# A change to a kernel

A Trainium2 kernel in raw Bass. Each change is traced through the code before it is run; then its result is given, and at the end why.

## The inputs

From the reference program:

~~~python
kernel_name = 'mk_xattn_seq_d1_seqx_r4_dbc7b7'
~~~

The reference program's inputs, by name, type and shape:

~~~text
x: float32 [16, 128, 320]
ctx_2048: float32 [16, 128, 512]
L0_xattn_to_q_w: float32 [320, 320]
L0_xattn_to_k_w: float32 [512, 320]
L0_xattn_to_v_w: float32 [512, 320]
L0_xattn_to_k_object_w: float32 [512, 320]
L0_xattn_to_v_object_w: float32 [512, 320]
L0_xattn_to_k_others_w: float32 [512, 320]
L0_xattn_to_v_others_w: float32 [512, 320]
L0_xattn_to_k_ip_w: float32 [512, 320]
L0_xattn_to_v_ip_w: float32 [512, 320]
L0_xattn_to_out_w: float32 [320, 320]
L0_xattn_to_out_b: float32 [320]
~~~

## The kernel

This version passes the check below. Parts that the changes do not touch are left out, as marked.

~~~python
from contextlib import ExitStack
import numpy as np
import concourse.bass as bass
from concourse import mybir
F32 = mybir.dt.float32
F32R = mybir.dt.float32r
BF16 = mybir.dt.bfloat16
ALU = mybir.AluOpType
ACT = mybir.ActivationFunctionType
AX_X = mybir.AxisListType.X
B, S, C, CA = 16, 128, 320, 512
H, HD = 20, 16
G = 4
N_TXT, N_OBJ, N_OTH = 77, 4, 4
N_IP = S - N_TXT - N_OBJ - N_OTH
N_BIG = N_TXT + N_IP
N_SML = N_OBJ
PAIRS = B // 2
T2 = 2 * S
SCALE = 1.0 / float(np.sqrt(HD))
KC = CA // 128
XC = [128, 128, C - 256]
HT = 4
NT = H // HT
SLOTS_Q = [0, 0, 0, 1, 1, 2]
SLOTS_K = [0, 1, 2, 0, 1, 0]
KS = 16 * len(SLOTS_Q)
HH = H // 2
MS = 3 * G
MR = MS * HH
TERMS_C = [(128, k, i, j) for k in range(2) for i, j in ((0, 0), (0, 1), (1, 0))] + [(128, 2, 0, 0), (XC[2], 2, 1, 0)]
OW = (G + 1) * HD
CHUNKS_01, CHUNK_2 = 0, 1
Q_ORDER, K_ORDER = (CHUNKS_01, CHUNK_2), (CHUNK_2, CHUNKS_01)
RELAY = 12 * 16
N_VDMA = 4 * 16
class Pair:
    def __init__(self, index, parity, use):
        self.i, self.par, self.use = index, parity, use
def pair(i):
    return Pair(i, i % 2, i // 2)
def build(nc, xT, xn, cM, cS, wq, wkt, wvt, wki, wvi, wko, wvo, wkh, wvh, wo, bo, ident_d, krow_d, ind_d, out):
    ctx = ExitStack()
    with ctx:
        def sb(name, shape, dt=F32):
            return ctx.enter_context(nc.sbuf_tensor(name, shape, dt))
        def ps(name, shape):
            return ctx.enter_context(nc.psum_tensor(name, shape, F32))
        def sem(name):
            return ctx.enter_context(nc.semaphore(name))
        wq_then_on = sb("wq_then_on", [128, 3 * C])
        wo_then_res = sb("wo_then_res", [128, 3 * C])
        wq_sb = wq_then_on[:, :].rearrange("p (k n) -> p k n", k=3)
        wo_sb = wo_then_res[:, :].rearrange("p (k n) -> p k n", k=3)
        wk_sb = [sb(f"wk_sb{g}", [128, KC, C]) for g in range(2)]
        wv_sb = [sb(f"wv_sb{g}", [128, KC, C]) for g in range(2)]
# ... lines 57 to 62 left out
        bias = sb("bias", [128, C])
# ... lines 64 to 67 left out
        wq_h = [sb(f"wq_h{k}", [128, 3, C], F32R) for k in range(2)]
        wo_h = [sb(f"wo_h{k}", [128, 3, C], F32R) for k in range(2)]
        wv_h = [[sb(f"wv_h{g}{k}", [128, KC, C], F32R) for k in range(2)] for g in range(2)]
        xT_sb = sb("xT_sb", [128, 2, 3, T2])
        cT_sb = sb("cT_sb", [128, 2, KC, 2 * N_BIG])
# ... lines 73 to 90 left out
        vs_dram = nc.dram_tensor("vs_dram", (PAIRS, 2, 2 * N_SML, C), F32, kind="Internal").ap()
# ... lines 92 to 94 left out
        mT = sb("mT", [MR, 2, 128], BF16)
        pT = wks_then_pT[:, :].rearrange("p (t j s) -> p t j s", t=NT, j=HT)
        rz = sb("rz", [128, 2, HT, G])
        og = wvs_then_og[:, :].rearrange("p (b h g d) -> p b h g d", b=2, h=H, g=G)
        os = vsm_then_os[:, :].rearrange("p (h y d) -> p h y d", h=H, y=2)
        on = wq_then_on[:, 0:2 * 3 * 128].rearrange("p (b n) -> p b n", b=2)
        oT = [sb(f"oT{k}", [128, 2, 3 - k, 128], F32R) for k in range(2)]
        res = wo_then_res[:, 0:2 * C].rearrange("p (b n) -> p b n", b=2)
        ps_s = [ps(f"ps_s{k}", [128, HT, S]) for k in range(2)]
        ps_t = [ps(f"ps_t{k}", [128, HT, S]) for k in range(2)]
        ps_o = [ps(f"ps_o{k}", [128, 512]) for k in range(2)]
        ps_p = [ps(f"ps_p{k}", [128, 512]) for k in range(2)]
        w_ks, w_vs, w_q, w_k, w_v, w_o = (sem(n) for n in ("w_ks", "w_vs", "w_q", "w_k", "w_v", "w_o"))
        consts, zeros, spread_in, krow_in = sem("consts"), sem("zeros"), sem("spread_in"), sem("krow_in")
        w_hi, w_lo, x_hi, x_lo, c_hi, c_lo = (sem(n) for n in ("w_hi", "w_lo", "x_hi", "x_lo", "c_hi", "c_lo"))
        x_in = [sem(f"x_in{p}") for p in range(2)]
        c_in = [sem(f"c_in{p}") for p in range(2)]
        xn_in = [sem(f"xn_in{b}") for b in range(2)]
        casts = sem("casts")
        q_done, k_done, v_done = sem("q_done"), sem("k_done"), sem("v_done")
        q_hi, k_hi, q_rest, k_rest = sem("q_hi"), sem("k_hi"), sem("q_rest"), sem("k_rest")
        q_mid, k_mid, k_small = sem("q_mid"), sem("k_mid"), sem("k_small")
        q_parts, k_parts = sem("q_parts"), sem("k_parts")
        q_st = [sem(f"q_st{p}") for p in range(2)]
        k_st = [sem(f"k_st{p}") for p in range(2)]
        v_put, vip_out = sem("v_put"), sem("vip_out")
        v_in = [sem(f"v_in{p}") for p in range(2)]
        s_done, s_max, m_chain, m_parts = sem("s_done"), sem("s_max"), sem("m_chain"), sem("m_parts")
        mt_done, mt_out, m_st = sem("mt_done"), sem("mt_out"), sem("m_st")
        t_done, t_exp, pv_done = sem("t_done"), sem("t_exp"), sem("pv_done")
        z_inv, o_norm, o_half, o_sum = sem("z_inv"), sem("o_norm"), sem("o_half"), sem("o_sum")
        ot_low, x_low2, o_tail = sem("ot_low"), sem("x_low2"), sem("o_tail")
        ot_done, ot_out, out_done, xb_done, res_done = (
            sem(n) for n in ("ot_done", "ot_out", "out_done", "xb_done", "res_done"))
        stored = [sem(f"stored{b}") for b in range(2)]
        sm_k, sm_v, sm_hi, sm_rest, sm_mid, sm_parts, sm_vout, sm_dram = (
            sem(n) for n in ("sm_k", "sm_v", "sm_hi", "sm_rest", "sm_mid", "sm_parts", "sm_vout", "sm_dram"))
        block = ctx.enter_context(nc.Block())
        @block.sync
        def _(sp):
            xn_v = xn.rearrange("(p b q) n -> p b q n", b=2, q=S)
            out_v = out.rearrange("(p b q) n -> p b q n", b=2, q=S)
            def addresses(i, *tensors):
                if not isinstance(i, int):
                    for t in tensors:
                        sp.snap(i * (t.size() // t.shape[0]) * 4)
            def load_x_turned(i, p):
                sp.dma_start(xT_sb[:, p, :, :], xT[i].rearrange("(k p) t -> p k t", p=128)).then_inc(x_in[p], 16)
            def load_tokens(i, p):
                load_x_turned(i, p)
                sp.dma_start(cT_sb[:, p, :, :], cM[i].rearrange("(k p) t -> p k t", p=128)).then_inc(c_in[p], 16)
            def load_next(q):
                addresses(q.i, xT, cM)
                sp.wait_ge(v_done, 3 * (q.i - 1))
                load_tokens(q.i, q.par)
            def stack(q, parts, slots, to, part_done, done, order):
                for n, c in enumerate(order):
# ... lines 152 to 160 left out
            def stack_q(q):
                stack(q, qp, SLOTS_Q, qst, (q_hi, q_mid, q_parts), q_st, Q_ORDER)
            def stack_k(q):
                sp.wait_ge(k_small, 2 * q.i + 1)
                stack(q, kp_v, SLOTS_K, kst, (k_hi, k_mid, k_parts), k_st, K_ORDER)
            def spread_v(q):
                for g in range(2):
                    k0 = N_BIG + g * N_SML
                    sp.dma_start(vbd[k0:k0 + N_SML, q.par, :, 2 + g, :],
                                 vs_dram[q.i, :, g * N_SML:(g + 1) * N_SML, :].rearrange("b t n -> t b n"))\
                      .then_inc(v_in[q.par], 16)
                sp.wait_ge(vip_out, q.i + 1)
                for b in range(2):
                    sp.dma_start(vbd[N_TXT:N_BIG, q.par, b, 1, :], vip[b * N_IP:(b + 1) * N_IP, :])\
                      .then_inc(v_in[q.par], 16)
            def load_x(a, b):
                sp.dma_start(xn_sb[:, b, :], xn_v[a, b]).then_inc(xn_in[b], 16)
            def store(a, b):
                sp.wait_ge(res_done, 2 * a + b + 1)
                sp.dma_start(out_v[a, b], res[:, b, :]).then_inc(stored[b], 16)
            def step(q, a, first=False):
                if a is not None:
                    if not first:
                        sp.wait_ge(xb_done, 2 * a - 1)
                    load_x(a, 0)
                if q is not None:
                    stack_k(q)
                    stack_q(q)
                if a is not None:
                    if not first:
                        store(a - 1, 1)
                        sp.wait_ge(xb_done, 2 * a)
                    load_x(a, 1)
                if q is not None:
                    if not (isinstance(q.i, int) and q.i < 2):
                        sp.wait_ge(pv_done, 2 * NT * (q.i - 1))
                    spread_v(q)
                if a is not None:
                    store(a, 0)
            load_x_turned(0, 0)
            sp.dma_start(wq_sb[:, :, :], wq.rearrange("(k p) n -> p k n", p=128)).then_inc(w_q, 16)
            sp.dma_start(cS_sb[:, :, :], cS.rearrange("(k p) t -> p k t", p=128)).then_inc(w_ks, 16)
            for g, wk in enumerate((wko, wkh)):
                sp.dma_start(wks_sb[:, g, :, :], wk.rearrange("(k p) n -> p k n", p=128)).then_inc(w_ks, 16)
            sp.dma_start(cT_sb[:, 0, :, :], cM[0].rearrange("(k p) t -> p k t", p=128)).then_inc(c_in[0], 16)
            for g, wk in enumerate((wkt, wki)):
                sp.dma_start(wk_sb[g][:, :, :], wk.rearrange("(k p) n -> p k n", p=128)).then_inc(w_k, 16)
            for g, wv in enumerate((wvo, wvh)):
                sp.dma_start(wvs_sb[:, g, :, :], wv.rearrange("(k p) n -> p k n", p=128)).then_inc(w_vs, 16)
            for g, wv in enumerate((wvt, wvi)):
                sp.dma_start(wv_sb[g][:, :, :], wv.rearrange("(k p) n -> p k n", p=128)).then_inc(w_v, 16)
            load_tokens(1, 1)
            sp.dma_start(wo_sb[:, :, :], wo.rearrange("(k p) n -> p k n", p=128)).then_inc(w_o, 16)
            stack_q(pair(0))
            sp.dma_start(ident[:, :], ident_d).then_inc(consts, 16)
            sp.dma_start(krow_f[:, :], krow_d).then_inc(consts, 16)
            sp.dma_start(bias[:, :], bo.partition_broadcast(128)).then_inc(consts, 16)
            stack_k(pair(0))
            for p in range(2):
                for b in range(2):
                    sp.dma_start(vbd[:, p, b, G, :], ind_d).then_inc(spread_in, 16)
            sp.wait_ge(casts, 4)
            for p in range(2):
                sp.dma_start(kst[p][KS:KS + MS, :, :], krow[:, :].rearrange("r (o t) -> r o t", o=1)
                             .to_broadcast([MS, H, T2])).then_inc(krow_in, 16)
            sp.wait_ge(sm_vout, 2)
            for g in range(2):
                sp.dma_start(vs_dram.rearrange("p b r n -> (p b) r n")[:, g * N_SML:(g + 1) * N_SML, :],
                             vsm[:, g, :]).then_inc(sm_dram, 16)
            sp.wait_ge(sm_dram, 32)
            sp.wait_ge(zeros, 1)
            spread_v(pair(0))
            load_next(pair(2))
            sp.wait_ge(w_lo, 4)
            step(pair(1), 0, first=True)
            load_next(pair(3))
            step(pair(2), 1)
            with sp.Fori(0, (PAIRS - 4) // 2) as j:
                load_next(Pair(4 + 2 * j, 0, 2 + j))
                step(Pair(3 + 2 * j, 1, 1 + j), 2 + 2 * j)
                load_next(Pair(5 + 2 * j, 1, 2 + j))
                step(Pair(4 + 2 * j, 0, 2 + j), 3 + 2 * j)
            step(pair(PAIRS - 1), PAIRS - 2)
            step(None, PAIRS - 1)
            store(PAIRS - 1, 1)
            for b in range(2):
                sp.wait_ge(stored[b], 16 * PAIRS)
        @block.tensor
        def _(pe):
            def q_chunk(q, to, c):
                cols = slice(c * 128, c * 128 + XC[c])
                if isinstance(q.i, int) and q.i == 0:
                    terms = [(wq_sb[0:XC[k], k, cols], xT_sb[0:XC[k], q.par, k, :]) for k in range(3)]
                else:
                    terms = [(wq_h[i][0:rows, k, cols], xT_h[j][0:rows, k, :]) for rows, k, i, j in TERMS_C]
                for n, (w, x) in enumerate(terms):
                    mm = nc.tensor.matmul(to, w, x, start=(n == 0), stop=(n == len(terms) - 1))
                return mm
            def project_q01(q):
                if isinstance(q.i, int) and q.i == 0:
                    pe.wait_ge(w_q, 16)
                    pe.wait_ge(x_in[0], 16)
                else:
                    pe.wait_ge(k_rest, 2 * q.i + 1)
                    pe.wait_ge(x_lo, q.i)
                    pe.wait_ge(x_low2, q.i)
                for c in range(2):
                    mm = q_chunk(q, ps_p[0][:, c * T2:(c + 1) * T2], c)
                mm.then_inc(q_done, 1)
            def project_q2(q):
                if not (isinstance(q.i, int) and q.i == 0):
                    pe.wait_ge(k_rest, 2 * q.i + 2)
                q_chunk(q, ps_p[1][0:XC[2], 0:T2], 2).then_inc(q_done, 1)
            def k_chunk(q, bank, at, c):
                w = XC[c]
                view = ps_p[bank][0:w, at:at + T2].rearrange("p (b t) -> p b t", b=2)
                for g, (t0, n) in enumerate(((0, N_TXT), (N_TXT, N_IP))):
                    rhs = cT_sb[:, q.par, :, 2 * t0:2 * (t0 + n)].rearrange("p k (b t) -> p k b t", b=2)
                    for k in range(KC):
                        mm = nc.tensor.matmul(view[:, :, t0:t0 + n], wk_sb[g][:, k, c * 128:c * 128 + w],
                                              rhs[:, k, :, :], start=(k == 0), stop=(k == KC - 1))
                return mm
            def project_k2(q):
                pe.wait_ge(c_in[q.par], 16 * (q.use + 1))
                if isinstance(q.i, int) and q.i == 0:
                    pe.wait_ge(q_rest, 1)
                else:
                    pe.wait_ge(vip_out, q.i)
                k_chunk(q, 0, 0, 2).then_inc(k_done, 1)
            def project_k01(q, c):
                if c == 0:
                    if isinstance(q.i, int) and q.i == 0:
                        pe.wait_ge(q_rest, 2)
                    else:
                        pe.wait_ge(v_put, 2 * q.i)
                    k_chunk(q, 1, 0, 0)
                else:
                    k_chunk(q, 1, T2, 1).then_inc(k_done, 1)
            def project_v(q, n, part=(0, 1)):
                if 0 in part:
                    if n < 2 and isinstance(q.i, int) and q.i == 0:
                        pe.wait_ge(k_rest, 1 + n)
                    elif n < 2:
                        pe.wait_ge(q_rest, 2 * q.i + 1 + n)
                    else:
                        pe.wait_ge(v_put, 2 * q.i + 1)
                    if n == 0 and not (isinstance(q.i, int) and q.i == 0):
                        pe.wait_ge(c_lo, q.i)
                t0, m = [(0, N_TXT), (N_TXT, N_TXT), (2 * N_TXT, 2 * N_IP)][n]
                if isinstance(q.i, int) and q.i == 0:
                    terms = [(cT_sb[:, 0, k, t0:t0 + m], wv_sb[n // 2][:, k, :]) for k in range(KC)]
                else:
                    terms = [(cT_h[i][:, k, t0:t0 + m], wv_h[n // 2][j][:, k, :])
                             for k in range(KC) for i, j in ((0, 0), (0, 1), (1, 0))]
                half = len(terms) // 2
                for i in range(half * part[0], half * (part[-1] + 1)):
                    mm = nc.tensor.matmul(ps_p[n % 2][0:m, 0:C], *terms[i], start=(i == 0), stop=(i == len(terms) - 1))
                if 1 in part:
                    mm.then_inc(v_done, 1)
# ... lines 320 to 333 left out
            def turn_maxima(a, b):
                n = 2 * a.i + b
                pe.wait_ge(m_parts, n + 1)
                for half in range(2):
                    mm = nc.tensor.matmul(ps_s[1][0:MR, half, :], mp[:, half, :, :, :].rearrange("p a g h -> p (a g h)"),
                                          identb[:, :], start=True, stop=True)
                mm.then_inc(mt_done, 1)
            def exp_tile(a, b, t, fresh, last=False):
                n = 2 * a.i + b
                bank = t_bank(b, 1 + t)
                if last and t < 2:
                    pe.wait_ge(t_exp, NT * n + t - 1)
                    if b == 0 and t == 0:
                        pe.wait_ge(res_done, n - 1)
                elif t >= 2:
                    pe.wait_ge(t_exp, NT * n + t - 1)
                elif not fresh:
                    if t == 1:
                        pe.wait_ge(ot_low, n)
                    elif not (first_pair(a) and b == 1):
                        pe.wait_ge(res_done, n - 1)
                if t == 0:
                    pe.wait_ge(m_st, 16 * (n + 1))
                for j in range(HT):
                    h = t * HT + j
                    mm = nc.tensor.matmul(ps_t[bank][:, j, :], kst[a.par][:, h, b * S:(b + 1) * S],
                                          qst[a.par][:, h, b * S:(b + 1) * S], start=True, stop=True)
                mm.then_inc(t_done, 1)
# ... lines 362 to 375 left out
            def turn_heads(n, b, last=False):
                if last:
                    bank = ps_p[0][:, :]
                    if b == 1:
                        pe.wait_ge(ot_low, n - 1)
                    else:
                        pe.wait_ge(vip_out, PAIRS)
                else:
                    bank = ps_t[t_bank(b, 0)][:, :, :].rearrange("p j t -> p (j t)")
                    pe.wait_ge(t_exp, NT * n)
                pe.wait_ge(o_sum, n)
                for c in range(3):
                    cols = slice(c * 128, (c + 1) * 128)
                    mm = nc.tensor.transpose(bank[:, cols], on[:, 1 - b, cols], ident[:, :])
                mm.then_inc(ot_done, 1)
            def turn_heads_tail(c):
                if c == 0:
                    pe.wait_ge(ot_low, B - 1)
                pe.wait_ge(o_tail, (2, 4, 6)[c])
                cols = slice(c * 128, (c + 1) * 128)
                to = ps_p[0][:, cols] if c < 2 else ps_s[0][:, 0, :]
                mm = nc.tensor.transpose(to, on[:, 1, cols], ident[:, :])
                if c > 0:
                    mm.then_inc(ot_done, 1)
            def output(n, b, last=False):
# ... lines 401 to 408 left out
                for m, (rows, k, i, j) in enumerate(TERMS_C):
                    if last and n == B and k == 2 and TERMS_C[m - 1][1] == 1:
                        pe.wait_ge(ot_low, B + 1)
                    mm = nc.tensor.matmul(bank[:, 0:C], oT[j][0:rows, 1 - b, k, :], wo_h[i][0:rows, k, :],
                                          start=(m == 0), stop=(m == len(TERMS_C) - 1))
                mm.then_inc(out_done, 1)
            def attend(a, b, fresh, nxt, nb):
                n = 2 * a.i + b
                if nxt is not None:
                    if nb == 0:
                        pe.wait_ge(q_st[nxt.par], RELAY * (nxt.use + 1))
                        pe.wait_ge(k_st[nxt.par], RELAY * (nxt.use + 1))
                    score_tile(nxt, nb, 0, False)
                    score_tile(nxt, nb, 1, False)
                for t in range(NT):
                    value_tile(a, b, t, fresh)
                    if t + 2 < NT:
                        exp_tile(a, b, t + 2, fresh)
                        if nxt is not None:
                            score_tile(nxt, nb, t + 2, False)
                if not fresh:
                    output(n, b)
                if nxt is not None:
                    turn_maxima(nxt, nb)
            def step(q, a, first=False, last=False):
                if first:
                    for t in range(2, 4):
                        score_tile(a, 0, t, True)
                    project_k2(q)
                    score_tile(a, 0, 4, True)
                    project_k01(q, 0)
                    pe.wait_ge(casts, 4)
                    turn_maxima(a, 0)
                    project_k01(q, 1)
                elif q is not None:
                    project_k2(q)
                    for c in range(2):
                        project_k01(q, c)
                if first:
                    pe.wait_ge(w_lo, 4)
                    project_q01(q)
                    project_q2(q)
                    pe.wait_ge(krow_in, 32)
                    for t in range(2):
                        exp_tile(a, 0, t, True)
                    pe.wait_ge(spread_in, 64)
                    pe.wait_ge(consts, 48)
                else:
                    turn_heads(2 * a.i, 0)
                    exp_tile(a, 0, 0, False)
                    if q is not None:
                        project_q01(q)
                    exp_tile(a, 0, 1, False)
                    if q is not None:
                        project_q2(q)
                attend(a, 0, first, a, 1)
                if q is not None:
                    project_v(q, 0)
                    if not last:
                        project_v(q, 1)
                turn_heads(2 * a.i + 1, 1)
                if q is not None:
                    project_v(q, 2)
                for t in range(2):
                    exp_tile(a, 1, t, False)
                attend(a, 1, False, q, 0)
            pe.wait_ge(casts, 2)
            for _ in range(9):
                nc.tensor.matmul(ps_t[0][:, :, :], qp[:, 0, 0, 0:128], qp[:, 0, 0:2, :], start=True, stop=True)
            project_q01(pair(0))
            project_q2(pair(0))
            pe.wait_ge(w_ks, 48)
            small_k = ps_s[0][:, :, :].rearrange("p j t -> p (j t)")
            for g in range(2):
                for c in range(3):
# ... lines 484 to 545 left out
        def _(act):
            def q_high(q, c):
                act.wait_ge(q_done, 2 * q.i + 1 + c)
                if c == 0:
                    if not (isinstance(q.i, int) and q.i == 0):
                        act.wait_ge(q_st[1 - q.par], RELAY * (q.use + q.par))
                    nc.scalar.activation(qp[:, 0, 0:2, :].rearrange("p c t -> p (c t)"), ps_p[0][:, :],
                                         ACT.Copy).then_inc(q_hi, 1)
                else:
                    nc.scalar.activation(qp[0:XC[2], 0, 2, :], ps_p[1][0:XC[2], 0:T2], ACT.Copy).then_inc(q_hi, 1)
            def k_small_out(q):
                if not (isinstance(q.i, int) and q.i == 0):
                    act.wait_ge(k_st[1 - q.par], RELAY * (q.use + q.par))
                small = ksm[:, :, :, :, :].rearrange("p a c (i b) r -> p i (a c) b r", b=2)
                nc.scalar.activation(kp[:, :, :, :, N_BIG:S].rearrange("p a c b r -> p (a c) b r"),
                                     small[:, q.i, :, :, :], ACT.Copy).then_inc(k_small, 2)
            def k_high(q, n):
                act.wait_ge(k_done, 2 * q.i + 1 + n)
                if K_ORDER[n] == CHUNKS_01:
                    src = ps_p[1][:, :].rearrange("p (m t) -> p m t", t=S)
                    dst = kp[:, 0, 0:2, :, :].rearrange("p c b t -> p (c b) t")
                    nc.scalar.activation(dst[:, :, 0:N_BIG], src[:, :, 0:N_BIG], ACT.Copy).then_inc(k_hi, 1)
                else:
                    src = ps_p[0][0:XC[2], 0:T2].rearrange("p (m t) -> p m t", t=S)
                    nc.scalar.activation(kp[0:XC[2], 0, 2, :, 0:N_BIG], src[:, :, 0:N_BIG], ACT.Copy).then_inc(k_hi, 1)
            def q_middle(q, c):
                act.wait_ge(q_rest, 2 * q.i + 1 + c)
                rows, cs = (128, slice(0, 2)) if c == 0 else (XC[2], slice(2, 3))
                nc.scalar.activation(qp[0:rows, 1, cs, :], qr[0:rows, cs, :], ACT.Copy).then_inc(q_mid, 1)
            def k_middle(q, n):
                act.wait_ge(k_rest, 2 * q.i + 1 + n)
                rows, cs = (128, slice(0, 2)) if K_ORDER[n] == CHUNKS_01 else (XC[2], slice(2, 3))
                nc.scalar.activation(kp[0:rows, 1, cs, :, 0:N_BIG].rearrange("p c b t -> p (c b) t"),
                                     kr[0:rows, cs, :, :].rearrange("p c b t -> p (c b) t"), ACT.Copy).then_inc(k_mid, 1)
            def v_text(q, b, last=False):
                act.wait_ge(v_done, 3 * q.i + (3 if last else 1 + b))
                nc.scalar.activation(vbd[0:N_TXT, q.par, b, 0, :], ps_p[b][0:N_TXT, 0:C], ACT.Copy).then_inc(v_put, 1)
            def v_image(q, last=False):
                act.wait_ge(v_done, 3 * q.i + (2 if last else 3))
                if not (isinstance(q.i, int) and q.i == 0):
                    act.wait_ge(v_in[1 - q.par], N_VDMA * (q.use + q.par))
                nc.scalar.activation(vip[:, :], ps_p[0][0:2 * N_IP, 0:C], ACT.Copy).then_inc(vip_out, 1)
            def heads_out(n, b, last=False):
                act.wait_ge(ot_done, n)
                flat = ps_p[0][:, :] if last else ps_t[t_bank(b, 0)][:, :, :].rearrange("p j t -> p (j t)")
                dst = oT[0][:, 1 - b, :, :].rearrange("p c t -> p (c t)")
                nc.scalar.activation(dst, flat[:, 0:384], ACT.Copy).then_inc(ot_out, 1)
            def maxima_out(a, b):
                n = 2 * a.i + b
                act.wait_ge(mt_done, n + 1)
                if not (first_pair(a) and b == 0):
                    act.wait_ge(m_st, 16 * n)
                nc.scalar.activation(mT[:, :, :], ps_s[1][0:MR, 0:2, :], ACT.Copy).then_inc(mt_out, 1)
                act.wait_ge(mt_out, n + 1)
                act.dma_start(qst[a.par][KS:KS + MS, :, b * S:(b + 1) * S],
                              mT[:, :, :].rearrange("p f q -> p (f q)")).then_inc(m_st, 16)
            def exponentials(a, b, t, fresh):
                n = 2 * a.i + b
                bank = t_bank(b, 1 + t)
                act.wait_ge(t_done, NT * n + t + 1)
                if not fresh:
                    act.wait_ge(pv_done, NT * (n - 1) + t + 1)
                nc.scalar.activation(pT[:, t, :, :], ps_t[bank][:, :, :], ACT.Exp, scale=SCALE)\
                  .then_inc(t_exp, 1)
            def high_halves(q):
                act.wait_ge(x_in[q.par], 16 * (q.use + 1))
                act.wait_ge(q_done, 2 * q.i)
                nc.scalar.activation(xT_h[0][:, :, :], xT_sb[:, q.par, :, :], ACT.Copy).then_inc(x_hi, 1)
            def high_context(q):
                act.wait_ge(c_in[q.par], 16 * (q.use + 1))
                act.wait_ge(v_done, 3 * q.i)
                nc.scalar.activation(cT_h[0][:, :, :], cT_sb[:, q.par, :, :], ACT.Copy).then_inc(c_hi, 1)
            def attend(a, b, fresh, nxt, nb, middle=None):
                for t in range(2, NT):
                    exponentials(a, b, t, fresh)
                    if t == 3 and middle is not None:
                        q_middle(middle, 1)
                if nxt is not None:
                    maxima_out(nxt, nb)
            def step(q, a, first=False, last=False):
                if q is not None:
                    if not first:
                        high_halves(q)
                        high_context(q)
                    k_small_out(q)
                    k_high(q, 0)
                    k_middle(q, 0)
                    if first:
                        maxima_out(a, 0)
                    k_high(q, 1)
                if not first:
                    heads_out(2 * a.i, 0)
                if q is not None:
                    k_middle(q, 1)
                if not first:
                    exponentials(a, 0, 0, False)
                if q is not None:
                    q_high(q, 0)
                if not first:
                    exponentials(a, 0, 1, False)
                if q is not None:
                    q_middle(q, 0)
                    q_high(q, 1)
                if first:
                    for t in range(2):
                        exponentials(a, 0, t, True)
                attend(a, 0, first, a, 1, q)
                if q is not None:
                    v_text(q, 0)
                    if not last:
                        v_text(q, 1)
                heads_out(2 * a.i + 1, 1)
                exponentials(a, 1, 0, False)
                if q is not None:
                    v_image(q, last)
                exponentials(a, 1, 1, False)
                attend(a, 1, False, q, 0)
            q_high(pair(0), 0)
            q_middle(pair(0), 0)
            q_high(pair(0), 1)
            q_middle(pair(0), 1)
            nc.scalar.activation(wq_h[0][:, :, :], wq_sb[:, :, :], ACT.Copy).then_inc(w_hi, 1)
            act.wait_ge(sm_k, 1)
            small_k = ps_s[0][:, :, :].rearrange("p j t -> p (j t)")
            nc.scalar.activation(ksm[:, 0, :, :, :].rearrange("p c b r -> p (c b r)"), small_k[:, 0:384],
                                 ACT.Copy).then_inc(sm_hi, 1)
            act.wait_ge(sm_parts, 1)
            k_small_out(pair(0))
            k_high(pair(0), 0)
            k_middle(pair(0), 0)
            k_high(pair(0), 1)
            k_middle(pair(0), 1)
            act.wait_ge(w_v, 32)
            for g in range(2):
                nc.scalar.activation(wv_h[g][0][:, :, :], wv_sb[g][:, :, :], ACT.Copy).then_inc(w_hi, 1)
            act.wait_ge(w_o, 16)
            nc.scalar.activation(wo_h[0][:, :, :], wo_sb[:, :, :], ACT.Copy).then_inc(w_hi, 1)
            for g in range(2):
                act.wait_ge(sm_v, g + 1)
                nc.scalar.activation(vsm[:, g, :], ps_o[g][0:B * N_SML, 0:C], ACT.Copy).then_inc(sm_vout, 1)
            act.wait_ge(zeros, 1)
            v_text(pair(0), 0)
            v_text(pair(0), 1)
            v_image(pair(0))
            high_halves(pair(1))
            high_context(pair(1))
            step(pair(1), pair(0), first=True)
            step(pair(2), pair(1))
            with act.Fori(0, (PAIRS - 4) // 2) as j:
                step(Pair(3 + 2 * j, 1, 1 + j), Pair(2 + 2 * j, 0, 1 + j))
                step(Pair(4 + 2 * j, 0, 2 + j), Pair(3 + 2 * j, 1, 1 + j))
            step(pair(PAIRS - 1), pair(PAIRS - 2), last=True)
            a = pair(PAIRS - 1)
            v_text(a, 1, last=True)
            heads_out(B - 2, 0, last=True)
            for b in range(2):
                for t in range(NT):
# ... lines 703 to 706 left out
                    exponentials(a, b, t, False)
            act.wait_ge(ot_done, B)
            nc.scalar.activation(oT[0][:, 1, 0:2, :].rearrange("p c t -> p (c t)"), ps_p[0][:, 0:256],
                                 ACT.Copy).then_inc(ot_out, 1)
            act.wait_ge(ot_done, B + 1)
            nc.scalar.activation(oT[0][:, 1, 2, :], ps_s[0][:, 0, :], ACT.Copy).then_inc(ot_out, 1)
        @block.vector
        def _(dve):
            def q_low(q, c):
                dve.wait_ge(q_hi, 2 * q.i + 1 + c)
                if not (isinstance(q.i, int) and q.i == 0):
                    dve.wait_ge(q_parts, 2 * q.i)
                if c == 0:
                    nc.vector.tensor_tensor(qr[:, 0:2, :].rearrange("p c t -> p (c t)"), ps_p[0][:, :],
                                            qp[:, 0, 0:2, :].rearrange("p c t -> p (c t)"), ALU.subtract).then_inc(q_rest, 1)
                else:
                    nc.vector.tensor_tensor(qr[0:XC[2], 2, :], ps_p[1][0:XC[2], 0:T2], qp[0:XC[2], 0, 2, :],
                                            ALU.subtract).then_inc(q_rest, 1)
            def k_low(q, n):
                dve.wait_ge(k_hi, 2 * q.i + 1 + n)
                if not (isinstance(q.i, int) and q.i == 0):
                    dve.wait_ge(k_parts, 2 * q.i)
                if K_ORDER[n] == CHUNKS_01:
                    src = ps_p[1][:, :].rearrange("p (m t) -> p m t", t=S)
                    hi = kp[:, 0, 0:2, :, :].rearrange("p c b t -> p (c b) t")
                    dst = kr[:, 0:2, :, :].rearrange("p c b t -> p (c b) t")
                    nc.vector.tensor_tensor(dst, src[:, :, 0:N_BIG], hi[:, :, 0:N_BIG], ALU.subtract).then_inc(k_rest, 1)
                else:
                    src = ps_p[0][0:XC[2], 0:T2].rearrange("p (m t) -> p m t", t=S)
                    nc.vector.tensor_tensor(kr[0:XC[2], 2, :, :], src[:, :, 0:N_BIG], kp[0:XC[2], 0, 2, :, 0:N_BIG],
                                            ALU.subtract).then_inc(k_rest, 1)
            def maxima(a, b, t, fresh):
                n = 2 * a.i + b
                dve.wait_ge(s_done, NT * n + t + 1)
                if t == 0 and not fresh:
                    dve.wait_ge(m_parts, n)
                src, hs = ps_s[t % 2], slice(t * HT, (t + 1) * HT)
                nc.vector.tensor_reduce(nm[:, hs, 0:1], src[:, :, 0:N_TXT], AX_X, ALU.max, negate=True)
                nc.vector.tensor_reduce(nm[:, hs, 1:2], src[:, :, N_TXT:N_BIG], AX_X, ALU.max, negate=True)
            def maxima_small(t):
                src, hs = ps_s[t % 2], slice(t * HT, (t + 1) * HT)
                nc.vector.tensor_reduce(nm[:, hs, 2:4], src[:, :, N_BIG:S].rearrange("p j (g t) -> p j g t", g=2),
                                        AX_X, ALU.max, negate=True).then_inc(s_max, 1)
            def split_maxima(a, b, link):
                n = 2 * a.i + b
                nm_v = nm[:, :, :].rearrange("p (h f) g -> p f g h", f=2)
                if link == 0:
                    dve.wait_ge(s_max, NT * (n + 1))
                    nc.vector.tensor_copy(mp[:, :, 0, :, :], nm_v).then_inc(m_chain, 1)
                elif link == 1:
                    dve.wait_ge(m_chain, 3 * n + 1)
                    nc.vector.tensor_tensor(nmr[:, :, :, :], nm_v, mp[:, :, 0, :, :], ALU.subtract).then_inc(m_chain, 1)
                elif link == 2:
                    dve.wait_ge(m_chain, 3 * n + 2)
                    nc.vector.tensor_copy(mp[:, :, 1, :, :], nmr[:, :, :, :]).then_inc(m_chain, 1)
                else:
                    dve.wait_ge(m_chain, 3 * n + 3)
                    nc.vector.tensor_tensor(mp[:, :, 2, :, :], nmr[:, :, :, :], mp[:, :, 1, :, :], ALU.subtract).then_inc(m_parts, 1)
            def heads_of(bank):
                return ps_o[bank][:, 0:HT * OW].rearrange("p (j w) -> p j w", w=OW)
            def invert(a, b, t):
                n = 2 * a.i + b
                bank = (n0(b) + t) % 2
                dve.wait_ge(pv_done, NT * n + t + 1)
                nc.vector.reciprocal(rz[:, bank, :, :], heads_of(bank)[:, :, G * HD:G * HD + G]).then_inc(z_inv, 1)
            def normalise(a, b, t, fresh):
                n = 2 * a.i + b
# ... lines 774 to 781 left out
            def x_low(q):
                low = slice(XC[2], 128)
                dve.wait_ge(x_hi, q.i)
                nc.vector.tensor_tensor(xT_h[0][low, 2, :], xT_sb[low, q.par, 2, :],
                                        xT_h[0][low, 2, :].bitcast(F32), ALU.subtract).then_inc(x_low2, 1)
            def heads_low(n, b, last=False):
                dve.wait_ge(ot_out, n)
                flat = ps_p[0][:, :] if last else ps_t[t_bank(b, 0)][:, :, :].rearrange("p j t -> p (j t)")
                low = slice(XC[2], 128)
                nc.vector.tensor_tensor(oT[1][:, 1 - b, :, :].rearrange("p c t -> p (c t)"), flat[:, 0:256],
                                        oT[0][:, 1 - b, 0:2, :].rearrange("p c t -> p (c t)").bitcast(F32), ALU.subtract)
                nc.vector.tensor_tensor(oT[0][low, 1 - b, 2, :], flat[low, 256:384],
                                        oT[0][low, 1 - b, 2, :].bitcast(F32), ALU.subtract).then_inc(ot_low, 1)
            def sum_tail(t):
                heads = slice(t * HT, (t + 1) * HT)
                if t == 0:
                    dve.wait_ge(ot_done, B - 2)
                dve.wait_ge(o_norm, NT * (B - 1) + t + 1)
                for at in (t * HT,) if t < NT - 1 else (t * HT, H):
                    nc.vector.tensor_reduce(on[:, 1, at * HD:(at + HT) * HD].rearrange("p (h d) -> p h d", d=HD),
                                            og[:, 1, heads, :, :].rearrange("p h g d -> p h d g"), AX_X, ALU.add)\
                      .then_inc(o_tail, 1)
            def result(n, b, last=False):
                dve.wait_ge(out_done, n)
                dve.wait_ge(xb_done, n)
                flat = ps_p[1][:, :] if last else ps_t[t_bank(b, NT + 1)][:, :, :].rearrange("p j t -> p (j t)")
                nc.vector.tensor_tensor(res[:, 1 - b, :], flat[:, 0:C], xb[:, 1 - b, :], ALU.add).then_inc(res_done, 1)
            def attend(a, b, fresh, nxt, nb, low=None):
                if nxt is not None:
                    maxima(nxt, nb, 0, False)
                    maxima_small(0)
                for t in range(NT):
                    ahead = nxt is not None and t + 1 < NT
                    if ahead:
                        maxima(nxt, nb, t + 1, False)
                    tail = nxt is not None and t == NT - 2
                    invert(a, b, t)
                    if ahead:
                        maxima_small(t + 1)
                    if tail:
                        split_maxima(nxt, nb, 0)
                    normalise(a, b, t, fresh)
                    if t == 1 and low is not None:
                        q_low(low, 1)
                    if tail:
                        for link in range(1, 4):
                            split_maxima(nxt, nb, link)
                if not fresh:
                    if b == 1 and not first_pair(a):
                        dve.wait_ge(stored[0], 16 * a.i)
                    if b == 0 and not second_pair(a):
                        dve.wait_ge(stored[1], 16 * (a.i - 1))
                    result(2 * a.i + b, b)
            def step(q, a, first=False):
                if q is not None:
                    if first:
                        for t in range(NT):
                            if t == NT - 1:
                                k_low(q, 0)
                            maxima(a, 0, t, True)
                            maxima_small(t)
                        for link in range(4):
                            split_maxima(a, 0, link)
                        x_low(q)
                        k_low(q, 1)
                    else:
                        x_low(q)
                        k_low(q, 0)
                        k_low(q, 1)
                if not first:
                    heads_low(2 * a.i, 0)
                if q is not None:
                    q_low(q, 0)
                attend(a, 0, first, a, 1, q)
                heads_low(2 * a.i + 1, 1)
                attend(a, 1, False, q, 0)
            small_k = ps_s[0][:, :, :].rearrange("p j t -> p (j t)")
            nc.vector.memset(qp[:, 0, 0:2, :], 0.0).then_inc(casts, 1)
            nc.vector.memset(small_k, 0.0).then_inc(casts, 1)
            for c in range(2):
                q_low(pair(0), c)
            dve.wait_ge(sm_hi, 1)
            nc.vector.tensor_tensor(ksr.rearrange("p c b r -> p (c b r)"), small_k[:, 0:384],
                                    ksm[:, 0, :, :, :].rearrange("p c b r -> p (c b r)"), ALU.subtract).then_inc(sm_rest, 1)
            dve.wait_ge(sm_rest, 1)
            nc.vector.tensor_copy(ksm[:, 1, :, :, :], ksr).then_inc(sm_mid, 1)
            dve.wait_ge(sm_mid, 1)
            nc.vector.tensor_tensor(ksm[:, 2, :, :, :], ksr, ksm[:, 1, :, :, :], ALU.subtract).then_inc(sm_parts, 1)
            for c in range(2):
                k_low(pair(0), c)
            dve.wait_ge(w_hi, 4)
            for full, halves in ((wq_sb, wq_h), (wo_sb, wo_h)):
                nc.vector.tensor_tensor(halves[1][:, :, :], full[:, :, :], halves[0][:, :, :].bitcast(F32),
                                        ALU.subtract).then_inc(w_lo, 1)
            for g in range(2):
                nc.vector.tensor_tensor(wv_h[g][1][:, :, :], wv_sb[g][:, :, :], wv_h[g][0][:, :, :].bitcast(F32),
                                        ALU.subtract).then_inc(w_lo, 1)
            dve.wait_ge(consts, 48)
            nc.vector.tensor_copy(identb[:, :], ident[:, :]).then_inc(casts, 1)
            nc.vector.tensor_copy(krow[:, :], krow_f[:, :]).then_inc(casts, 1)
            step(pair(1), pair(0), first=True)
            step(pair(2), pair(1))
            step(pair(3), pair(2))
            with dve.Fori(0, (PAIRS - 4) // 2) as j:
                step(Pair(4 + 2 * j, 0, 2 + j), Pair(3 + 2 * j, 1, 1 + j))
                step(Pair(5 + 2 * j, 1, 2 + j), Pair(4 + 2 * j, 0, 2 + j))
            a = pair(PAIRS - 1)
            for t in range(NT):
                maxima(a, 1, t, False)
                maxima_small(t)
            heads_low(B - 2, 0, last=True)
            for b in range(2):
                for t in range(NT):
                    if t == 0 and b == 0:
                        split_maxima(a, 1, 0)
                        split_maxima(a, 1, 1)
# ... lines 898 to 909 left out
            dve.wait_ge(ot_out, B)
            nc.vector.tensor_tensor(oT[1][:, 1, :, :].rearrange("p c t -> p (c t)"), ps_p[0][:, 0:256],
                                    oT[0][:, 1, 0:2, :].rearrange("p c t -> p (c t)").bitcast(F32),
                                    ALU.subtract).then_inc(ot_low, 1)
            dve.wait_ge(ot_out, B + 1)
            nc.vector.tensor_tensor(oT[0][XC[2]:128, 1, 2, :], ps_s[0][XC[2]:128, 0, :],
                                    oT[0][XC[2]:128, 1, 2, :].bitcast(F32), ALU.subtract).then_inc(ot_low, 1)
            dve.wait_ge(stored[1], 16 * (PAIRS - 1))
            result(B, 0, last=True)
        @block.gpsimd
        def _(pool):
            def sum_groups(n, b):
                pool.wait_ge(o_norm, NT * (n + 1))
                g_v = og[:, b, :, :, :].rearrange("p h (x y) d -> p h x (y d)", x=2)
                s_v = os[:, :, :, :].rearrange("p h y d -> p h (y d)")
                nc.gpsimd.tensor_tensor(s_v, g_v[:, :, 0, :], g_v[:, :, 1, :], ALU.add).then_inc(o_half, 1)
                pool.wait_ge(o_half, n + 1)
                nc.gpsimd.tensor_tensor(on[:, b, 0:C].rearrange("p (h d) -> p h d", d=HD), os[:, :, 0, :], os[:, :, 1, :],
                                        ALU.add)
                nc.gpsimd.tensor_tensor(on[:, b, C:384].rearrange("p (h d) -> p h d", d=HD), os[:, 16:H, 0, :],
                                        os[:, 16:H, 1, :], ALU.add).then_inc(o_sum, 1)
            def add_bias(a, b):
                pool.wait_ge(xn_in[b], 16 * (a + 1))
                nc.gpsimd.tensor_tensor(xb[:, b, :], xn_sb[:, b, :], bias[:, :], ALU.add).then_inc(xb_done, 1)
            def q_split(q, c):
                rows, cs = (128, slice(0, 2)) if c == 0 else (XC[2], slice(2, 3))
                pool.wait_ge(q_mid, 2 * q.i + 1 + c)
                nc.gpsimd.tensor_tensor(qp[0:rows, 2, cs, :], qr[0:rows, cs, :], qp[0:rows, 1, cs, :],
                                        ALU.subtract).then_inc(q_parts, 1)
            def k_split(q):
                for n in range(2):
                    rows, cs = (128, slice(0, 2)) if K_ORDER[n] == CHUNKS_01 else (XC[2], slice(2, 3))
                    def view(x):
                        return x.rearrange("p c b t -> p (c b) t")
                    rest = view(kr[0:rows, cs, :, :])
                    mid = view(kp[0:rows, 1, cs, :, 0:N_BIG])
                    pool.wait_ge(k_mid, 2 * q.i + 1 + n)
                    nc.gpsimd.tensor_tensor(view(kp[0:rows, 2, cs, :, 0:N_BIG]), rest, mid, ALU.subtract).then_inc(k_parts, 1)
            def low_halves(q):
                pool.wait_ge(x_hi, q.i)
                nc.gpsimd.tensor_tensor(xT_h[1][:, :, :], xT_sb[:, q.par, 0:2, :],
                                        xT_h[0][:, 0:2, :].bitcast(F32), ALU.subtract).then_inc(x_lo, 1)
            def low_context(q):
                pool.wait_ge(c_hi, q.i)
                nc.gpsimd.tensor_tensor(cT_h[1][:, :, :], cT_sb[:, q.par, :, :], cT_h[0][:, :, :].bitcast(F32),
                                        ALU.subtract).then_inc(c_lo, 1)
            def finish(a, b):
                n = 2 * a.i + b - 1
                if not (first_pair(a) or (second_pair(a) and b == 0)):
                    pool.wait_ge(ot_done, n - 1)
                    pool.wait_ge(res_done, n - 1)
                sum_groups(n, 1 - b)
                add_bias(a.i - (1 - b), 1 - b)
            def step(q, a, first=False):
                if not first:
                    finish(a, 0)
                if q is not None:
                    low_halves(q)
                    k_split(q)
                    low_context(q)
                    q_split(q, 0)
                    q_split(q, 1)
                finish(a, 1)
            nc.gpsimd.memset(vbd[:, :, :, 0:G, :].rearrange("p q b g n -> p (q b) (g n)"), 0.0).then_inc(zeros, 1)
            for c in range(2):
                q_split(pair(0), c)
            k_split(pair(0))
            pool.wait_ge(consts, 48)
            pool.wait_ge(sm_dram, 32)
            step(pair(1), pair(0), first=True)
            step(pair(2), pair(1))
            step(pair(3), pair(2))
            with pool.Fori(0, (PAIRS - 4) // 2) as j:
                step(Pair(4 + 2 * j, 0, 2 + j), Pair(3 + 2 * j, 1, 1 + j))
                step(Pair(5 + 2 * j, 1, 2 + j), Pair(4 + 2 * j, 0, 2 + j))
            step(None, pair(PAIRS - 1))
            pool.wait_ge(res_done, B - 2)
            add_bias(PAIRS - 1, 1)
def t_bank(b, position):
    return (b * (NT + 2) + position) % 2
def n0(b):
    return b * NT
def first_pair(a):
    return isinstance(a.i, int) and a.i == 0
def second_pair(a):
    return isinstance(a.i, int) and a.i == 1
def kernel(**inputs):
# ... lines 997 to 1004 left out
    def twice(a):
        return np.ascontiguousarray(np.concatenate([a, a[..., 256:C, :]], axis=-2))
# ... lines 1007 to 1030 left out
    for name, a in arrays.items():
        args.append(nc.dram_tensor("in_" + name, a.shape, F32, kind="ExternalInput").ap())
    out = nc.dram_tensor("out_0", (B * S, C), F32, kind="ExternalOutput").ap()
# ... lines 1034 to 1037 left out
~~~

## The check

Each version is built for the chip and then run in the instruction-level simulator with its race detector on. The run must end, and the outputs must be finite and agree with the reference within bounds. A version can fail by a data race, a semaphore race, a deadlock, NaN or inf, wrong values, a read of memory that it has not written, or a refusal by the build. The simulator fills memory that was never written with NaN and refuses most reads of bytes that still belong to an earlier tile. The race detector takes semaphore waits and drains, with what follows from them, as order. Queue order serves between TensorE's matmuls and transposes, except in the row-tile case below; on another engine it does not order a compute instruction's write after an earlier compute instruction's read, whatever the distance. It also counts as data races, when nothing orders them, two engines on one PSUM bank and 32-partition quadrant, reads included; two matmuls from different row tiles of one tiling mode into one bank and quadrant; and two Pool instructions in which different Q7 cores both read or both write the same 16 partitions, the cores being counted from each operand's start partition. A wait on an engine's compute instruction covers its earlier compute instructions. Most reads of SBUF or PSUM bytes last written under another tensor's name are refused, padding included.

## Change 1, to the kernel above

~~~diff
--- before.py
+++ after.py
@@ -209,16 +209,16 @@
                 sp.dma_start(wvs_sb[:, g, :, :], wv.rearrange("(k p) n -> p k n", p=128)).then_inc(w_vs, 16)
             for g, wv in enumerate((wvt, wvi)):
                 sp.dma_start(wv_sb[g][:, :, :], wv.rearrange("(k p) n -> p k n", p=128)).then_inc(w_v, 16)
-            load_tokens(1, 1)
-            sp.dma_start(wo_sb[:, :, :], wo.rearrange("(k p) n -> p k n", p=128)).then_inc(w_o, 16)
             stack_q(pair(0))
             sp.dma_start(ident[:, :], ident_d).then_inc(consts, 16)
             sp.dma_start(krow_f[:, :], krow_d).then_inc(consts, 16)
+            stack_k(pair(0))
+            load_tokens(1, 1)
             sp.dma_start(bias[:, :], bo.partition_broadcast(128)).then_inc(consts, 16)
-            stack_k(pair(0))
             for p in range(2):
                 for b in range(2):
                     sp.dma_start(vbd[:, p, b, G, :], ind_d).then_inc(spread_in, 16)
+            sp.dma_start(wo_sb[:, :, :], wo.rearrange("(k p) n -> p k n", p=128)).then_inc(w_o, 16)
             sp.wait_ge(casts, 4)
             for p in range(2):
                 sp.dma_start(kst[p][KS:KS + MS, :, :], krow[:, :].rearrange("r (o t) -> r o t", o=1)
@@ -231,7 +231,7 @@
             sp.wait_ge(zeros, 1)
             spread_v(pair(0))
             load_next(pair(2))
-            sp.wait_ge(w_lo, 4)
+            sp.wait_ge(w_lo, 3)
             step(pair(1), 0, first=True)
             load_next(pair(3))
             step(pair(2), 1)
@@ -445,7 +445,7 @@
                     for c in range(2):
                         project_k01(q, c)
                 if first:
-                    pe.wait_ge(w_lo, 4)
+                    pe.wait_ge(w_lo, 3)
                     project_q01(q)
                     project_q2(q)
                     pe.wait_ge(krow_in, 32)
@@ -462,6 +462,8 @@
                     if q is not None:
                         project_q2(q)
                 attend(a, 0, first, a, 1)
+                if first:
+                    pe.wait_ge(w_lo, 4)
                 if q is not None:
                     project_v(q, 0)
                     if not last:
@@ -650,6 +652,9 @@
                     for t in range(2):
                         exponentials(a, 0, t, True)
                 attend(a, 0, first, a, 1, q)
+                if first:
+                    act.wait_ge(w_o, 16)
+                    nc.scalar.activation(wo_h[0][:, :, :], wo_sb[:, :, :], ACT.Copy).then_inc(w_hi, 1)
                 if q is not None:
                     v_text(q, 0)
                     if not last:
@@ -678,8 +683,6 @@
             act.wait_ge(w_v, 32)
             for g in range(2):
                 nc.scalar.activation(wv_h[g][0][:, :, :], wv_sb[g][:, :, :], ACT.Copy).then_inc(w_hi, 1)
-            act.wait_ge(w_o, 16)
-            nc.scalar.activation(wo_h[0][:, :, :], wo_sb[:, :, :], ACT.Copy).then_inc(w_hi, 1)
             for g in range(2):
                 act.wait_ge(sm_v, g + 1)
                 nc.scalar.activation(vsm[:, g, :], ps_o[g][0:B * N_SML, 0:C], ACT.Copy).then_inc(sm_vout, 1)
@@ -722,6 +725,9 @@
                 else:
                     nc.vector.tensor_tensor(qr[0:XC[2], 2, :], ps_p[1][0:XC[2], 0:T2], qp[0:XC[2], 0, 2, :],
                                             ALU.subtract).then_inc(q_rest, 1)
+            def low_half(full, halves):
+                nc.vector.tensor_tensor(halves[1][:, :, :], full[:, :, :], halves[0][:, :, :].bitcast(F32),
+                                        ALU.subtract).then_inc(w_lo, 1)
             def k_low(q, n):
                 dve.wait_ge(k_hi, 2 * q.i + 1 + n)
                 if not (isinstance(q.i, int) and q.i == 0):
@@ -853,6 +859,9 @@
                 if q is not None:
                     q_low(q, 0)
                 attend(a, 0, first, a, 1, q)
+                if first:
+                    dve.wait_ge(w_hi, 4)
+                    low_half(wo_sb, wo_h)
                 heads_low(2 * a.i + 1, 1)
                 attend(a, 1, False, q, 0)
             small_k = ps_s[0][:, :, :].rearrange("p j t -> p (j t)")
@@ -869,14 +878,12 @@
             nc.vector.tensor_tensor(ksm[:, 2, :, :, :], ksr, ksm[:, 1, :, :, :], ALU.subtract).then_inc(sm_parts, 1)
             for c in range(2):
                 k_low(pair(0), c)
-            dve.wait_ge(w_hi, 4)
-            for full, halves in ((wq_sb, wq_h), (wo_sb, wo_h)):
-                nc.vector.tensor_tensor(halves[1][:, :, :], full[:, :, :], halves[0][:, :, :].bitcast(F32),
-                                        ALU.subtract).then_inc(w_lo, 1)
+            dve.wait_ge(w_hi, 1)
+            low_half(wq_sb, wq_h)
             for g in range(2):
-                nc.vector.tensor_tensor(wv_h[g][1][:, :, :], wv_sb[g][:, :, :], wv_h[g][0][:, :, :].bitcast(F32),
-                                        ALU.subtract).then_inc(w_lo, 1)
-            dve.wait_ge(consts, 48)
+                dve.wait_ge(w_hi, 2 + g)
+                low_half(wv_sb[g], wv_h[g])
+            dve.wait_ge(consts, 32)
             nc.vector.tensor_copy(identb[:, :], ident[:, :]).then_inc(casts, 1)
             nc.vector.tensor_copy(krow[:, :], krow_f[:, :]).then_inc(casts, 1)
             step(pair(1), pair(0), first=True)
~~~

### Trace

1. The hunks in the diff's order:
- SP prologue: `load_tokens(1, 1)` (x_in[1], c_in[1]) and the `wo_sb` load (w_o) move later. `stack_k(pair(0))` moves ahead of the `bias` load. ident, krow_f and bias keep that order on `consts`.
- SP: the wait on `w_lo` drops from 4 to 3.
- PE `step` first: the wait on `w_lo` drops to 3 before `project_q01`.
- PE: a new `w_lo` 4 wait follows `attend(a, 0, ...)`.
- ACT `step` first: it gains the `w_o` wait and the `wo_h[0]` cast (w_hi).
- ACT prologue: it loses those two lines.
- DVE: helper `low_half` is added (w_lo).
- DVE `step` first: `w_hi` 4 and `low_half(wo_sb, wo_h)` are placed after `attend(a, 0)`.
- DVE prologue: the `w_hi` waits become 1, 2, 3, and `consts` 48 becomes 32 before `identb` and `krow` are copied.

2. SP order. Does moving `stack_k(pair(0))` ahead of `load_tokens(1, 1)` block anything? The printed part waits for `k_small` >= 1. `k_small_out(pair(0))` on ACT adds 2 and runs before ACT's `w_v` wait. The body of `stack` is partly left out, but its arguments are `k_hi`, `k_mid` and `k_parts`. For pair 0 these come from ACT and Pool code that needs neither `x_in[1]` nor `w_o`. `high_halves(pair(1))`, which needs `x_in[1]` at 16, comes after `v_image(pair(0))`. No cycle is visible in the printed lines.

3. Count of `w_hi`. ACT now gives 1 at wq, 2 and 3 at wv_h[0] and wv_h[1], and 4 at wo in `step`. DVE waits for 1 before reading `wq_h[0]`, `2 + g` = 2 and 3 before `wv_h[g][0]`, and 4 before `wo_h[0]`. All four increments come from one engine, whose queue the Trainium skill calls strict FIFO, so each threshold names one increment. These waits match the new order.

4. Count of `w_lo`. DVE gives 1 at wq, 2 and 3 at wv, 4 at wo. PE waits for 3 before `project_q01(pair(1))`, which reads `wq_h`. `project_v` reads `wv_h` after the wait for 4. `wo_h` is first read by `output(1, 1)` in `attend(a, 1, False, ...)`, also after the wait for 4. The reads are covered.

5. Does the late `wo` cast hang? PE reaches `w_lo` 4 after `attend(a, 0, True, a, 1)`, so `turn_maxima(a, 1)` has already been issued. ACT finishes `maxima_out(a, 1)` from that, then waits for `w_o` 16. SP issues that load before `wait_ge(casts, 4)`, and DVE's casts come after `w_hi` 3, which needs only `w_q` and `w_v`. ACT then raises `w_hi` to 4, DVE passes and raises `w_lo` to 4, and PE proceeds. DVE's `attend(a, 0, ...)` before it needs only `s_done` and `pv_done`, which PE has issued by then, together with whatever `normalise` waits for in its left-out lines. No ring appears.

6. Aliases of `wo_sb`. `res` shares `wo_then_res`. Its first write is `result(1, 1)` in DVE's `attend(a, 1, ...)`. ACT's read of `wo_sb` precedes it by `w_hi` 4. DVE's own read in `low_half` raises `w_lo` to 4, PE waits for that before `output(1, 1)`, and `result` waits for `out_done`. That chain orders the overwrite. `on` shares `wq_then_on`. Pool writes it after `o_norm`, which DVE raises well after `low_half(wq_sb, wq_h)`. This closes too.

7. SP's wait for `w_lo` 3. What does it still guard? SP next does `load_x(0, 0)` into `xn_sb`, whose allocation is in left-out lines. The store that reads `res` waits for `res_done`, which follows `w_lo` 4 on DVE. No printed line makes the lower value unsafe.

8. `consts` at 32. The increments are:
`sp.dma_start(ident[:, :], ident_d).then_inc(consts, 16)`
`sp.dma_start(krow_f[:, :], krow_d).then_inc(consts, 16)`
`sp.dma_start(bias[:, :], bo.partition_broadcast(128)).then_inc(consts, 16)`
The total is 48. The old DVE wait for 48 could be met only when all three had landed. The new `dve.wait_ge(consts, 32)` is meant to mean ident and krow_f. Can bias supply part of the 32?

9. The gap between krow_f and bias on SP holds `stack_k(pair(0))` and `load_tokens(1, 1)`. For bias to be excluded, SP would have to issue it after ident and krow_f have completed, or DVE would have to have passed its wait. The printed `k_small` wait, and the semaphores passed to `stack`, come from ACT and Pool work on the K projection. That work reads neither ident nor krow_f. Pool's `wait_ge(consts, 48)` and PE's `wait_ge(consts, 48)` both come later and do not gate it. DVE's copies come after `k_low(pair(0), c)` and the three `low_half` calls, and nothing that SP waits for before bias follows those copies: SP's `wait_ge(casts, 4)` stands after the bias issue. So bias may be in flight while ident or krow_f is unfinished and DVE has not yet waited.

10. Does the common SP queue order the completions? The Trainium skill's DMA page says completion is not FIFO per issuing engine, and that two DMAs in flight on one semaphore can let a wait pass on the later one's early completions. It asks for one semaphore per slot in flight. Thus 16 from bias and 16 from krow_f, or a mix of partial counts, can satisfy 32 with ident not landed. That is a wait which different increments can meet.

11. What follows from it: `tensor_copy(identb, ident)` and `tensor_copy(krow, krow_f)` would then also be unordered against their DMA writes. The data hazard is derived from the same wait. In an actual simulated order ident and krow_f, issued long before bias, would probably land first, so the values may look right. The ambiguity does not depend on that timing.

12. Ranking. The reshuffled `w_hi` and `w_lo` thresholds, the `wo_then_res` reuse and the new ACT and DVE positions all close. The one fault is the partial wait of 32 on a semaphore with three unordered DMA increments of 16. The forecast is a semaphore race reported at `consts`, with a data race on `ident` or `krow_f` as the second reading of the same fault.

Verdict before the run: it fails with a semaphore race (chance of passing: 9 in 100).

### Result

The version failed with a semaphore race.

~~~text
SemaphoreRace: SP (I-105) increments semaphore 106:consts from 32 to 48 and is not ordered after DVE (I-3073)'s wait for it >= 32, which can be met by SP (I-82) (incremented it to 16), SP (I-83) (incremented it to 32) and also by SP (I-83) (incremented it to 32) and this update: on hardware the wait may pass after either.
~~~

## Trying a fix

Steps 8 to 10 found this fault: SP I-82 and I-83 are the `ident` and `krow_f` loads, SP I-105 is `bias`, and DVE I-3073 waits for 32. The repair must order `bias` after both counted increments; a wait on SP keeps the 48 totals intact.

~~~diff
--- before.py
+++ after.py
@@ -215,4 +215,5 @@
             stack_k(pair(0))
             load_tokens(1, 1)
+            sp.wait_ge(consts, 32)
             sp.dma_start(bias[:, :], bo.partition_broadcast(128)).then_inc(consts, 16)
             for p in range(2):
~~~

SP issues `bias` only once `ident` and `krow_f` have given their 32, so the third increment cannot stand in for either. Both loads are already issued and need nothing later, so the new wait adds no ring. The waits for 48 still reach their total. The remaining risk is a second fault in left-out lines, such as a buffer sharing storage with `xn_sb` that the lowered `w_lo` wait exposes; no printed line shows one. Chance of passing: 89 in 100.

The patched version passed the check.

The run confirms that the race at `consts` is gone and that no second fault shows in the simulator; the patched version was not run on a chip. The patch cures the fault. It adds order: `bias` and all that SP issues after it wait for `ident` and `krow_f`. "The repair must order `bias` after both counted increments" is too strong: an issue ordered after DVE's wait would also do, and so would a semaphore of its own, with the waits for 48 changed to match.

## Why change 1 failed

A wait for part of a semaphore's total names particular DMAs only if a further increment is ordered after the wait, or after the increments that it counted. The message applies this rule, and it rests on the Trainium skill's DMA page: completion is not FIFO per issuing engine, and DMAs in flight on one semaphore can fill each other's count. Before the change, DVE waited for all 48. With the change, by that page, a chip could copy `identb` or `krow` from bytes that have not landed; that is likely rare, since both loads are issued much earlier.

The trace in hindsight. The forecast was right, by the real cause. Steps 8 to 10 decided it, and they hold. Step 5 is false in two details. DVE's `attend(a, 0, ...)` does not need only `s_done` and `pv_done`: its `q_low(low, 1)` also waits for `q_hi` and `q_parts`. And `w_hi` 3 does not need only `w_q` and `w_v`: the `wv_h` casts stand behind the K work of pair 0 in ACT's queue. ACT's `q_high(q, 1)`, Pool's `q_split(pair(0), c)` and that K work all stand ahead of the new waits, so step 5's conclusion holds. Steps 2 and 9 rested on the arguments of `stack`, whose body is partly left out, and step 5 on the left-out lines of `normalise`. The patched version keeps the moved loads and the new `w_hi` and `w_lo` thresholds, so its pass bears out the conclusions of steps 2 to 7 for the simulator. Step 11's data race on `ident` or `krow_f` is the same fault and was not reported; the patched version does not have it.

To carry over. When a wait is lowered to part of a semaphore's DMA total so that a later load need not have landed, check that the later load is issued only after that wait or after the counted loads have landed; otherwise it needs its own semaphore.
